# A change to a kernel

A Trainium2 kernel in raw Bass. Each change is traced through the code before it is run; then its result is given, and at the end why.

## The inputs

From the reference program:

~~~python
kernel_name = 'mk_decoder_preln_d1_seqx_r4_251c52'
~~~

The reference program's inputs, by name, type and shape:

~~~text
x: float32 [4, 1024, 256]
ctx_1024: float32 [4, 77, 256]
L0_attn_qkv_w: float32 [768, 256]
L0_attn_qkv_b: float32 [768]
L0_attn_proj_w: float32 [256, 256]
L0_attn_proj_b: float32 [256]
L0_xattn_Wk: float32 [256, 256]
L0_xattn_Wv: float32 [256, 256]
L0_xattn_bv: float32 [256]
L0_xattn_Wq: float32 [256, 256]
L0_xattn_bq: float32 [256]
L0_xattn_Wo: float32 [256, 256]
L0_xattn_bo: float32 [256]
L0_ffn_norm_weight: float32 [256]
L0_ffn_router_w: float32 [8, 256]
L0_ffn_router_b: float32 [8]
L0_ffn_fc1_w: float32 [8, 1024, 256]
L0_ffn_fc1_b: float32 [8, 1024]
L0_ffn_fc2_w: float32 [8, 256, 1024]
L0_ffn_fc2_b: float32 [8, 256]
~~~

## The kernel

This version passes the check below. Parts that the changes do not touch are left out, as marked.

~~~python
import numpy as np
from contextlib import ExitStack
import concourse.bass as bass
from concourse import mybir
from concourse.alu_op_type import AluOpType as ALU
ACT = mybir.ActivationFunctionType
AX = mybir.AxisListType
F32 = mybir.dt.float32
BF16 = mybir.dt.bfloat16
I32 = mybir.dt.int32
F32R = mybir.dt.float32r
P = 128
B, L, C = 4, 1024, 256
T = B * L
H, D = 16, 16
SK = 77
E, FF = 8, 1024
CAP = T // E
KC = C // P
CH = 512
NT = CH // P
G = 4
NG = H // G
KT = L // P
# ... lines 25 to 28 left out
VW = 32
EPS = 1e-5
MAGIC = float(0x5F3759DF)
CW = ("wp", "wk", "wv", "wq", "wo", "wr", "bp", "bo", "nw", "br", "bv", "bq")
class Chain:
    def __init__(self, eng, sem, base):
        self.eng, self.sem, self.base, self.n = eng, sem, base, 0
    def __call__(self, ins):
        ins.then_inc(self.sem, 1)
        self.n += 1
        self.eng.wait_ge(self.sem, self.base + self.n)
def turns(eng, turn, n):
    turn(0)
    with eng.Fori(1, n) as i:
# ... lines 43 to 50 left out
def rsqrt(v, step, y, x, t):
    guess(v, step, y, x, t)
    for _ in range(3):
        newton(v, step, y, x, t)
def statistics(v, step, x, st, mv, ve, scale=1.0, eps=EPS):
    for t in range(NT):
        ins = v.bn_stats(st[:, t, :], x[:, t, :])
        if t == NT - 1:
            step(ins)
    v.memset(ve, 0.0)
    for t in range(NT):
        ins = v.bn_aggr(mv[:, t, :], st[:, t, :])
# ... lines 63 to 69 stand in the diff
        sem = lambda n: ctx.enter_context(nc.semaphore(n))
# ... lines 71 to 103 stand in the diff
        s_pa = sem("a_leading_part")
        s_pb = sem("a_trailing_part")
        s_v0 = sem("a_v_filled")
        s_dch = sem("a_dve_step")
        s_pch = sem("a_pool_step")
        block = ctx.enter_context(nc.Block())
        def after(eng, s, n):
            if n > 0:
                eng.wait_ge(s, n)
        def store_v(sp, c):
            i, h = c // 2, c % 2
            sp.dma_start(vst[i][:, NT * h:NT * h + NT, :],
                         vsb[:, h].rearrange("p t h d -> p t (h d)")).then_inc(s_vs[h], 16)
        def store_qk(sp, c):
            i, h = c // 2, c % 2
            half = slice(CH * h, CH * h + CH)
            for f in range(4):
                for m in (1, 0):
                    dst = (qst, kst)[f // 2][i][8 * (f % 2):8 * (f % 2) + 8, 16 * m:16 * m + 16, half]
                    sp.dma_start(dst, parts[:, f, m, half].bitcast(F32)).then_inc(s_qs[h], 16)
        def last_stores(sp):
# ... lines 125 to 142 stand in the diff
                if c == J - 4:
                    for h in range(2):
                        sp.wait_ge(s_vs[h], 16)
                        sp.wait_ge(s_qs[h], 128)
                    sp.wait_ge(s_clear0, 4)
                if J - 4 <= c < J - 1:
                    load_group(sp, *group0, qst, kst, vst, 0, 0, part=c - J + 4)
        @block.scalar
# ... lines 151 to 168 stand in the diff
                    after(act, s_qs[c % 2], 128 * (c // 2))
                act.wait_ge(s_rt, n + 1)
                at = slice(CH * (c % 2) + P * t, CH * (c % 2) + P * t + P)
                nc.scalar.activation(parts[:, :, 0, at], ps[:, 6 + n % 2, :].rearrange("p (f n) -> p f n", f=4),
# ... lines 173 to 194 stand in the diff
        def _(dve):
            v = nc.vector
# ... lines 197 to 229 stand in the diff
                dve.wait_ge(s_pa, n + 1)
# ... lines 231 to 255 stand in the diff
            for n, a in enumerate(group0[:2]):
# ... lines 257 to 266 stand in the diff
                    ss = sn[:, n % KT, u::2].unsqueeze(1).to_broadcast([P, 2 * H, D // 2])
# ... lines 268 to 273 stand in the diff
        def _(pe):
            mm = nc.tensor.matmul
# ... lines 276 to 281 stand in the diff
                                  is_transpose=True, start=True, stop=True)
# ... lines 283 to 295 stand in the diff
                pe.wait_ge(s_rot, n + 1)
                after(pe, s_pb, n - 1)
                for f in range(4):
                    last = mm(ps[:, 6 + q, P * f:P * f + P], rot[:, c % 2, t, P * f:P * f + P], ident[:],
                              is_transpose=True, start=True, stop=True)
# ... lines 301 to 307 stand in the diff
                    project(NT * c + t)
                    if NT * c + t >= LAG:
                        rotated(NT * c + t - LAG)
                    if t == 1 and c + 1 < J:
# ... lines 312 to 317 stand in the diff
    for r in range(2):
        g.memset(a[HR * r + RZ:HR * r + HR, :, :].bitcast(F32), 0.0).then_inc(s, 1)
        pool.wait_ge(s, n + r + 1)
def load_group(sp, q, k, v, s_ld, qst, kst, vst, b, g, part=None):
    for s in range(2):
        if part not in (None, s):
            continue
        heads = slice(G * g + s, G * g + G, 2)
        for dst, src, runs in ((q, qst, ((0, 0, 16), (16, 0, 32))), (k, kst, ((0, 0, 32), (32, 0, 16)))):
            for to, lo, n in runs:
                sp.dma_start(dst[HR * s + to:HR * s + to + n, :, :].bitcast(F32),
                             src[b][heads][:, lo:lo + n, :].rearrange("h r n -> r h n")).then_inc(s_ld, 16)
    if part in (None, 2):
# ... lines 331 to 340 stand in the diff
    for n in ("b1", "b2", "w1", "w2"):
        if wait:
            wait(n)
        if n == "w1":
            sp.dma_start(ew[n][:], wts[n][e].rearrange("(k p) f -> p k f", p=P)).then_inc(s_ew[n], 16)
        elif n == "w2":
            sp.dma_start(ew[n][:], wts[n][e].rearrange("(f p) c -> p f c", p=P)).then_inc(s_ew[n], 16)
        elif n == "b1":
            sp.dma_start(ew[n][:, x], wts[n][e]).then_inc(s_ew[n][x], 16)
        else:
            sp.dma_start(ew[n][:, x], wts[n][e].partition_broadcast(P)).then_inc(s_ew[n][x], 16)
class Tail:
    def __init__(self, sb, sem, ost, dsum):
        self.ost, self.dsum = ost, dsum
        self.osb, self.rb, self.att = [sb(n, [P, 2, CH]) for n in ("b_out", "b_rec_spread", "b_att")]
        self.sT, self.rT = [sb(n, [P, 2, D]) for n in ("b_sums", "b_rec")]
# ... lines 357 to 359 left out
    def sums(self, sp, n, x):
        sp.wait_ge(self.s_oe, n + 1)
        for j in range(G):
            sp.dma_start(self.sT[VW * j:VW * j + VW, x, :], self.osb[VW * j + D:VW * j + D + 1, x, :])\
# ... lines 364 to 367 left out
    def spread(self, sp, n, x):
        sp.wait_ge(self.s_rec, n + 1)
        sp.dma_start(self.dsum[x].rearrange("j (p c) -> (j p) c", c=D), self.rT[:, x, :]).then_inc(self.s_ro, 16)
        sp.wait_ge(self.s_ro, 16 * n + 16)
        for j in range(G):
            sp.dma_start(self.rb[VW * j:VW * j + D, x, :], self.dsum[x][j:j + 1, :].to_broadcast([D, CH]))\
                .then_inc(self.s_rb, 16)
    def scale(self, pool, g, n, x, done):
# ... lines 376 to 385 left out
def attend(nc, ps, ident, group0, s_clear0, stores, last_stores, tail, cw, s_cw, wts, qst, kst, vst):
    ctx = ExitStack()
    with ctx:
        sb = lambda n, s, d=F32: ctx.enter_context(nc.sbuf_tensor(n, s, d))
        sem = lambda n: ctx.enter_context(nc.semaphore(n))
        two = lambda n: [sem(f"{n}0"), sem(f"{n}1")]
# ... lines 392 to 403 left out
        s_clear = [s_clear0] + [sem(f"b_pad_cleared{g}") for g in range(1, NG)]
        s_one = [sem(f"b_minus_rows_in{g}") for g in range(NG)]
        s_zero = sem("b_max_cleared")
        s_ld = [group0[3]] + [sem(f"b_loaded{g}") for g in range(1, NG)]
# ... lines 408 to 461 left out
        def _(sp):
            def rows(g, h):
# ... lines 464 to 469 left out
            def ones(g):
                sp.wait_ge(s_clear[g], 4)
                for s in range(2):
                    sp.dma_start(ks[g][HR * s + RS:HR * s + HR, :, :].bitcast(F32)
                                 .rearrange("r p (h c) -> r (p h) c", c=CH),
                                 minus[:].unsqueeze(1).to_broadcast([2, 2 * L // CH, CH])).then_inc(s_one[g], 16)
# ... lines 476 to 482 left out
            def body(i, first, last):
                n = before(i, first)
                for hg in range(NH):
# ... lines 486 to 493 left out
                    if not (last and hg == NH - 1):
                        sp.wait_ge(s_ra, n["rows"] + hg + 1)
# ... lines 496 to 505 left out
        def _(act):
            def take(m, x):
                act.wait_ge(s_pv, KT * (m + 1))
                if not (isinstance(m, int) and m < 2):
                    act.wait_ge(s_att, m - 1)
                nc.scalar.activation(osb[:, x, :], ps[:, PV, :], ACT.Copy).then_inc(s_oe, 1)
            def body(i, first, last):
                for hg in range(NH):
                    for kt in range(KT):
# ... lines 515 to 517 left out
                        for u in range(2):
# ... lines 519 to 521 left out
                            nc.scalar.activation(pr[:, S % NP, u], ps[:, 2 * u:2 * u + 2, :], ACT.Exp,
                                                 scale=D ** -0.5).then_inc(s_ex[u], 1)
# ... lines 524 to 526 left out
        def _(pool):
            g_ = nc.gpsimd
            def load(b, g):
                load_group(pool, qs[g], ks[g], vs[g], s_ld[g] if g else s_again, qst, kst, vst, b, g)
            g_.memset(minus[:], -1.0).then_inc(s_minus, 1)
            pool.wait_ge(s_minus, 1)
            for h in range(2):
                pool.wait_ge(stores[2][h], 16 * (B - 1))
                pool.wait_ge(stores[3][h], 128 * (B - 1))
# ... lines 536 to 566 left out
        def _(dve):
# ... lines 568 to 577 left out
            def rows(n, m, last):
# ... lines 579 to 582 left out
                v.tensor_tensor(mT[:, 1, :], rows_, mT[:, 0, :].bitcast(F32), ALU.subtract).then_inc(s_ra, 1)
# ... lines 584 to 609 left out
        def _(pe):
            def free(n, items, m):
                if m >= NR:
# ... lines 613 to 615 left out
                    else:
                        pe.wait_ge(s_ra, n["rows"] + count(lead, "rows"))
                elif "items" in n:
                    pe.wait_ge(s_mr, n["max"])
                    pe.wait_ge(s_ra, n["rows"])
            def maxima(k, n, items, m, last):
# ... lines 622 to 627 left out
                nc.tensor.matmul(ps[:, bank(last), :], qs[g][stack, p, at:at + P],
                                 ks[g][stack, p, CH * kh:CH * kh + CH], start=True, stop=True).then_inc(s_mm, 1)
            def rows(hg, n, items, m, last):
# ... lines 631 to 702 left out
def cross_attend(nc, ps, ident, tail, cw, s_w, ew, s_ew, sums, s_sum, lg, x, ost, wts, out, xrow):
    ctx = ExitStack()
    with ctx:
        sb = lambda n, s, d=F32: ctx.enter_context(nc.sbuf_tensor(n, s, d))
        sem = lambda n: ctx.enter_context(nc.semaphore(n))
        two = lambda n: [sem(f"{n}0"), sem(f"{n}1")]
        wp, wk, wv, wq, wo, wr, bp, bo, nw, br, bv, bq = [cw[n] for n in CW]
        J = 2 * B
        NS = J + 2
# ... lines 712 to 715 left out
        ones = sb("c_ones", [P, P])
# ... lines 717 to 730 left out
        xn = sb("c_xn", [P, 2, NT, C])
        z = sb("c_z", [P, 2, NT, C])
        attT = sb("c_attT", [P, 2, KC, CH])
        xnT = sb("c_xnT", [P, KC, CH])
        pT = sb("c_probsT", [SK, CH])
        st = sb("c_st", [P, 2 * NT, 6])
        mv = sb("c_mv", [P, NS, 2 * NT, 2])
        ve, rs, nm = [sb(f"c_{n}", [P, NS, 2 * NT]) for n in ("ve", "rs", "nm")]
        tm = sb("c_tm", [P, 2 * NT])
# ... lines 740 to 777 left out
        def after(eng, s, n):
            if n > 0:
                eng.wait_ge(s, n)
        @block.sync
        def _(sp):
            def load(j):
                b, q = j // 2, j % 2
                after(sp, s_m1, 2 * j - 2)
                if j == J - 2:
                    for h in range(2):
                        sp.wait_ge(tail.s_os[h], 16 * G * B * NG)
                sp.dma_start(attT[:, q], ost[b][q].rearrange("k p n -> p k n")).then_inc(s_at[q], 16)
                after(sp, s_xb, j - 1)
                sp.dma_start(xs[:, q], x[b, q].rearrange("t p c -> p t c")).then_inc(s_xi[q], 16)
            sp.dma_start(cT[:], wts["ctxT"]).then_inc(s_cx, 16)
            load(0)
            load(1)
            tail.sums(sp, LAST, 1)
            tail.spread(sp, LAST, 1)
            load_expert(sp, ew, s_ew, wts, 0, 0)
            for n in range(2):
                sp.dma_start(sums[n][:], wts[("blk", "low")[n]]).then_inc(s_sum, 16)
            tail.store(sp, LAST, B - 1, NG - 1, 1)
            for s in range(NS + 1):
                if s + 2 < J:
                    load(s + 2)
# ... lines 804 to 814 left out
        @block.scalar
        def _(act):
            copy = lambda o, a, **k: nc.scalar.activation(o, a, ACT.Copy, **k)
            def normalise(o, a, n, m, s):
                for t in range(NT):
                    u = NT * m + t
# ... lines 821 to 827 stand in the diff
            for e in range(KC):
                act.wait_ge(s_vp, e + 1)
                nc.scalar.activation(vp[:, e, :], ps[:, 2 + e, 0:ALLK], ACT.Identity, bias=bv[:, e:e + 1])\
                    .then_inc(s_vpe, 1)
            for k in range(KC):
                act.wait_ge(s_kq, k + 1)
                copy(kqw[:, :, k, 0:SK], ps[:, 6 + k, 0:ALLK].rearrange("p (b n) -> p b n", b=B), scale=C ** -0.5)\
# ... lines 835 to 837 left out
            copy(cb[:, :, 0:SK], ps[:, 0, 0:ALLK].rearrange("p (b n) -> p b n", b=B), scale=C ** -0.5)
            copy(csum[:], ps[:, 0, ALLK:ALLK + E]).then_inc(s_kqe, 1)
            def fold_values():
                for c in range(KC):
                    act.wait_ge(s_vt, c + 1)
                    nc.scalar.activation(voT[:, c, :], ps[:, 2 + c, 0:ALLK], ACT.Identity, bias=bo[:, c:c + 1])\
                        .then_inc(s_vte, 1)
                for g in range(2):
                    act.wait_ge(s_vo, g + 1)
                    copy(vo[:, 2 * g:2 * g + 2, :], ps[0:SK, (3, 7)[g], :].rearrange("p (b c) -> p b c", c=C))\
                        .then_inc(s_voe, 1)
                act.wait_ge(s_vo, 3)
                copy(vw[:], ps[0:SK, 2, 0:B * E].rearrange("p (b e) -> p b e", e=E)).then_inc(s_voe, 1)
            for s in range(NS + 1):
                if 0 <= s - 2 < J:
                    act.wait_ge(s_tp, s - 1)
                    copy(pT[:], ps[0:SK, 2, :]).then_inc(s_tpe, 1)
                if 0 <= s - 1 < J:
                    j = s - 1
                    act.wait_ge(s_st, s)
                    normalise(xn[:, j % 2], x1[:, j % 3], j, 0, s_na)
                if 0 <= s - 1 < J:
                    act.wait_ge(s_tn, s)
                    for k in range(KC):
                        last = copy(xnT[:, k, :], ps[:, k, :])
# ... lines 863 to 865 left out
                if 0 <= s - 3:
                    j = s - 3
                    act.wait_ge(s_st, s)
                    after(act, s_sr[j % 2], 16 * (j // 2))
                    normalise(z[:, j % 2], x2[:, j % 2], j + 2, 1, s_nb)
                if 0 <= s - 1 < J:
                    j = s - 1
                    act.wait_ge(s_mx, s)
                    for t in range(NT):
                        last = nc.scalar.activation(pe_[:, j % 2, t, :], sc[:, j, t, 0:SK], ACT.Exp,
                                                    bias=mx[:, j % 2, t:t + 1])
                    last.then_inc(s_ex, 1)
        @block.gpsimd
# ... lines 879 to 885 stand in the diff
                g.tensor_tensor(xb[:, j % 2], xs[:, j % 2], bp[:].unsqueeze(1).to_broadcast([P, NT, C]), ALU.add)\
                    .then_inc(s_xb, 1)
            bias(0)
            bias(1)
            tail.scale(pool, g, LAST, 1, NG * B)
            for j in range(2, J):
                bias(j)
        @block.vector
        def _(dve):
            v = nc.vector
            chain = Chain(dve, s_ch, 0)
# ... lines 897 to 903 stand in the diff
            v.tensor_copy(kqw[:, :, :, SK:SW], wrn[:].unsqueeze(1).to_broadcast([P, B, KC, E])).then_inc(s_set, 1)
            dve.wait_ge(s_one, 1)
            for k in range(KC):
                ins = v.tensor_scalar(bqb[:, k, :], ones[:], bq[:, k:k + 1], None, ALU.mult)
            ins.then_inc(s_set, 1)
            dve.wait_ge(s_set, 4)
# ... lines 910 to 916 left out
            def moments(m, a):
                for t in range(NT):
                    ins = v.bn_stats(st[:, NT * m + t, :], a[:, t, :])
                return ins
            def probabilities(j):
                x = j % 2
                dve.wait_ge(s_ex, j + 1)
                chain(v.tensor_reduce(sm[:, x], pe_[:, x], AX.X, ALU.add))
                chain(v.reciprocal(rc[:, x], sm[:, x]))
                v.tensor_tensor(pn[:, x], pe_[:, x], rc[:, x].unsqueeze(2).to_broadcast([P, NT, SK]),
                                ALU.mult).then_inc(s_pn, 1)
            for s in range(NS):
                first, second = s < J, 0 <= s - 2
                if first:
                    dve.wait_ge(s_xb, s + 1)
                    residual(s_m1, s_m1e, s, (4, 5), xb[:, s % 2], x1[:, s % 3])
                    ins = moments(0, x1[:, s % 3])
                if second:
                    j = s - 2
                    after(dve, s_so[j % 2], 16 * (j // 2))
                    after(dve, s_nb, j - 1)
                    residual(s_m2, s_m2e, j, (3, 7), x1[:, j % 3], x2[:, j % 2])
                    ins = moments(1, x2[:, j % 2])
                chain(ins)
                u = slice(0 if first else NT, 2 * NT if second else NT)
                for t in range(u.start, u.stop):
                    ins = v.bn_aggr(mv[:, s, t, :], st[:, t, :])
                chain(ins)
# ... lines 945 to 953 left out
                if 0 <= s - 1 < J:
# ... lines 955 to 958 left out
                    v.tensor_tensor(sc[:, j, :, 0:w], ps[:, 6, 0:NT * SZ].rearrange("p (t n) -> p t n", t=NT)[:, :, 0:w],
                                    cb[:, j // 2, 0:w].unsqueeze(1).to_broadcast([P, NT, w]), ALU.add).then_inc(s_sce, 1)
                    dve.wait_ge(s_sce, s)
                    v.tensor_reduce(mx[:, j % 2], sc[:, j, :, 0:SK], AX.X, ALU.max, negate=True).then_inc(s_mx, 1)
                newton(v, chain, *root)
                if 0 <= s - 1 < J:
                    probabilities(s - 1)
                newton(v, chain, *root)
                v.scalar_tensor_tensor(nm[:, s, u], mv[:, s, u, 0], -1.0, rs[:, s, u], ALU.mult, ALU.mult)\
                    .then_inc(s_st, 1)
            dve.wait_ge(s_sc, J + 1)
            ones_, twos = slice(0, NT), slice(NT, 2 * NT)
            v.tensor_copy(sc[:, J, :, SW:SZ], ps[:, 6, 0:NT * SZ].rearrange("p (t n) -> p t n", t=NT)[:, :, SW:SZ])
            v.tensor_tensor(ru[:], ve[:, 0:J, ones_], rs[:, 0:J, ones_], ALU.mult)
            chain(v.tensor_tensor(dm[:], mv[:, 0:J, ones_, 0], mv[:, 2:NS, twos, 0], ALU.subtract))
            over = lambda a: a.unsqueeze(3).to_broadcast([P, J, NT, E])
            v.tensor_tensor(lb[:], over(dm[:]), csum[:].unsqueeze(1).unsqueeze(1).to_broadcast([P, J, NT, E]), ALU.mult)
            chain(v.tensor_tensor(la[:], sc[:, 0:J, :, SK:SW], over(ru[:]), ALU.mult))
            chain(v.tensor_tensor(lb[:], lb[:], sc[:, 1:J + 1, :, SW:SZ], ALU.add))
            chain(v.tensor_tensor(la[:], la[:], lb[:], ALU.add))
            chain(v.tensor_tensor(la[:], la[:], over(rs[:, 2:NS, twos]), ALU.mult))
            v.tensor_tensor(lg[:].rearrange("p (j t) e -> p j t e", t=NT), la[:],
                            br[:].unsqueeze(1).unsqueeze(1).to_broadcast([P, J, NT, E]), ALU.add)
        @block.tensor
        def _(pe):
            mm = nc.tensor.matmul
            def product(o, ops):
                for m, (a, b) in enumerate(ops):
                    last = mm(o, a, b, start=(m == 0), stop=(m == len(ops) - 1))
                return last
            def project(j):
                q = j % 2
                pe.wait_ge(s_at[q], 16 * (j // 2) + 16)
                for t in range(NT):
                    if t % 2 == 0:
                        after(pe, s_m1e, 2 * j - 1 + t // 2)
                    last = product(ps[:, 4 + t // 2, C * (t % 2):C * (t % 2) + C],
# ... lines 996 to 1002 stand in the diff
            project(0)
            for e in range(KC):
                product(ps[:, 2 + e, 0:ALLK], [(wv[:, k, P * e:P * e + P], cT[:, k, :]) for k in range(KC)])\
                    .then_inc(s_vp, 1)
            pe.wait_ge(s_kpe, KC)
            for c in range(KC):
                product(ps[:, 6 + c, 0:ALLK], [(wq[:, k, P * c:P * c + P], kp[:, k, :]) for k in range(KC)])\
# ... lines 1010 to 1012 left out
            product(ps[:, 0, ALLK:ALLK + E], [(ones[:], wrn[:, k, :]) for k in range(KC)]).then_inc(s_kq, 1)
            def fold_values():
                pe.wait_ge(s_vpe, KC)
                for c in range(KC):
                    product(ps[:, 2 + c, 0:ALLK], [(wo[:, k, P * c:P * c + P], vp[:, k, :]) for k in range(KC)])\
                        .then_inc(s_vt, 1)
                pe.wait_ge(s_vte, KC)
                for b in range(B):
                    for c in range(KC):
                        last = mm(ps[0:SK, (3, 7)[b // 2], C * (b % 2) + P * c:C * (b % 2) + P * c + P],
                                  voT[:, c, SK * b:SK * b + SK], ident[:], is_transpose=True, start=True, stop=True)
# ... lines 1024 to 1029 left out
            for s in range(NS):
                if 0 <= s - 2 < J:
                    pe.wait_ge(s_pn, s - 1)
                    after(pe, s_tpe, s - 2)
                    for t in range(NT):
                        last = mm(ps[0:SK, 2, P * t:P * t + P], pn[:, s % 2, t, :], ident[:],
# ... lines 1036 to 1038 left out
                if 0 <= s - 2 < J:
                    j = s - 2
                    pe.wait_ge(s_tpe, s - 1)
                    for t in range(NT):
                        if t % 2 == 0:
                            after(pe, s_m2e, 2 * j - 1 + t // 2)
# ... lines 1045 to 1079 left out
def experts(nc, ps, ident, ew, s_w, sums, s_in, lg, nw, xrow, wts, out):
    ctx = ExitStack()
    with ctx:
        sb = lambda n, s, d=F32: ctx.enter_context(nc.sbuf_tensor(n, s, d))
        sem = lambda n: ctx.enter_context(nc.semaphore(n))
        two = lambda n: [sem(f"{n}0"), sem(f"{n}1")]
        NTT = T // P
# ... lines 1087 to 1134 left out
        wr = sb("d_wr", [P, E * NTT])
# ... lines 1136 to 1147 left out
        xh, xl = [sb(f"e_xT{n}", [P, KC, CAP], F32R) for n in ("h", "l")]
# ... lines 1149 to 1180 left out
        s_xh = sem("e_xT_leading_ready")
# ... lines 1182 to 1198 left out
        def _(sp):
            def turn(i):
                for x in range(2):
# ... lines 1202 to 1208 left out
                    load_expert(sp, ew, s_w, wts, n + 1, 1 - x, lambda kind: waits[kind]())
# ... lines 1210 to 1214 left out
        def _(act):
# ... lines 1216 to 1219 left out
            def split_w1(n):
                act.wait_ge(s_w["w1"], 16 * n + 16)
# ... lines 1222 to 1226 left out
            def split_w2(n, x, last):
                act.wait_ge(s_w["w2"], 16 * n + 16)
                if not (isinstance(n, int) and n < 2):
                    act.wait_ge(s_f2, 2 * n - 2)
                nc.scalar.activation(w2h[:, x], w2[:], ACT.Copy).then_inc(s_w2h, 1)
            def rows(n):
# ... lines 1233 to 1235 left out
                last.then_inc(s_xh, 1)
# ... lines 1237 to 1239 left out
            def body(i, last):
                for x in range(2):
                    n = 2 * i + x
                    act.wait_ge(s_w["b1"][x], 16 * i + 16)
                    if not (isinstance(n, int) and n == 0):
                        act.wait_ge(s_f2, 2 * n)
                    for f in range(FT):
# ... lines 1247 to 1250 left out
                        nc.scalar.activation(hf[:, f % NH, :], ps[:, UP[f % len(UP)], :], ACT.Gelu,
                                             bias=b1[:, x, f:f + 1]).then_inc(s_h, 1)
# ... lines 1253 to 1294 left out
        def _(dve):
# ... lines 1296 to 1308 left out
            v.tensor_tensor(z[:], lg[:], mx[:].unsqueeze(2).to_broadcast([P, NTT, E]), ALU.subtract).then_inc(s_z, 1)
# ... lines 1310 to 1435 left out
            def rows(n):
                dve.wait_ge(s_xh, n + 1)
# ... lines 1438 to 1450 left out
            def body(i, last):
                for x in range(2):
# ... lines 1453 to 1457 left out
                    for f in range(FT):
                        dve.wait_ge(s_h, FT * n + f + 1)
                        v.tensor_tensor(hl[:, f, :], hf[:, f % NH, :], hh[:, f, :], ALU.subtract).then_inc(s_hl, 1)
                        if start and f == 0:
                            dve.wait_ge(s_w2h, 1)
                            v.tensor_tensor(w2l[:, 0], w2[:], w2h[:, 0], ALU.subtract).then_inc(s_w2l, 1)
# ... lines 1464 to 1483 left out
                    dve.wait_ge(s_w["b2"][x], 16 * i + 16)
                    for h in range(2):
                        dve.wait_ge(s_f2, 2 * n + h + 1)
                        dve.wait_ge(s_y, CT * n)
                        v.tensor_tensor(yb[:, 2 * h:2 * h + 2, :],
                                        ps[:, 5 + h, :].rearrange("p (t c) -> p t c", c=C),
                                        b2[:, x, :].unsqueeze(1).to_broadcast([P, 2, C]), ALU.add).then_inc(s_yb, 1)
                        if more and h == 0:
                            dve.wait_ge(s_w2h, n + 2)
                            v.tensor_tensor(w2l[:, 1 - x], w2[:], w2h[:, 1 - x], ALU.subtract).then_inc(s_w2l, 1)
# ... lines 1494 to 1496 left out
        def _(pe):
            mm = nc.tensor.matmul
# ... lines 1499 to 1505 left out
            for k in range(BITS // 2):
                pe.wait_ge(s_cnt, k + 1)
                mm(ps[:, 1, 0:3], blkb[:], cnt[:], start=True, stop=True).then_inc(s_tot, 1)
            pe.wait_ge(s_tie, 1)
            mm(ps[:, 1, 4:5], blkb[:], above[:], start=True, stop=True)
            mm(ps[:, 1, 6:7], lowb[:], run[:, 2 * P - 1:2 * P], start=True, stop=True).then_inc(s_tit, 1)
            pe.wait_ge(s_sel, 1)
            mm(ps[:, 1, 8:9], lowb[:], run[:, 2 * P - 1:2 * P], start=True, stop=True).then_inc(s_set, 1)
# ... lines 1514 to 1534 left out
            def rows(i, x):
# ... lines 1536 to 1550 left out
            def body(i, last):
                for x in range(2):
# ... lines 1553 to 1556 left out
                    for f in range(FT):
# ... lines 1558 to 1560 left out
                        product(ps[:, UP[f % len(UP)], :], [(a[:, k, units], b[:, k, :]) for k in range(KC)
                                                      for a, b in ((w1h, xh), (w1h, xl), (w1l, xh))]).then_inc(s_f1, 1)
# ... lines 1563 to 1575 left out
                    for h in range(2):
                        if not (isinstance(n, int) and n == 0):
                            pe.wait_ge(s_yb, 2 * n + h - 1)
                        for t in range(2):
                            if h == 1 and t == 1 and more:
                                if x == 0:
                                    rows(i, 1)
                                else:
                                    rows(i + 1, 0)
                            tokens = slice(P * (2 * h + t), P * (2 * h + t) + P)
# ... lines 1586 to 1593 left out
_INS = ["x", "ctx_1024", "L0_attn_qkv_w", "L0_attn_qkv_b", "L0_attn_proj_w", "L0_attn_proj_b", "L0_xattn_Wk",
# ... lines 1595 to 1597 left out
def program(nc, a, out):
    scratch = lambda n, s, d=F32: nc.dram_tensor(n, s, d).ap()
    qst = scratch("q_stacks", (B, H, 32, L))
    kst = scratch("k_stacks", (B, H, 32, L))
    vst = scratch("v_tiles", (B, P, KT, H * VW))
    ost = scratch("attended", (B, 2, KC, P, CH))
    dsum = scratch("reciprocals", (2, G, CH))
    xrow = scratch("rows", (B, 2, NT, P, C))
    tiles = "(b h t p) c -> b h t p c"
    x5 = a["x"].rearrange(tiles, b=B, h=2, t=NT)
    out5 = out.rearrange(tiles, b=B, h=2, t=NT)
    shapes = {"wr": [P, KC, E], "br": [P, E], "bv": [P, KC], "bq": [P, KC], "bo": [P, KC], "nw": [P, KC], "bp": [P, C]}
    shapes.update({n: [P, KC, C] for n in ("wp", "wk", "wv", "wq", "wo")})
    with ExitStack() as ctx:
        hold = lambda n, s, d=F32, c=ctx: c.enter_context(nc.sbuf_tensor(n, s, d))
        signal = lambda n: ctx.enter_context(nc.semaphore(n))
        ps = ctx.enter_context(nc.psum_tensor("banks", [P, 8, 512], F32))
        ident = hold("ident", [P, P])
        cw = {n: hold(f"c_{n}", shapes[n]) for n in CW}
        s_id, s_ld0, s_cw, s_sum = [signal(n) for n in ("ident_in", "group0_loaded", "c_weights_in", "sums_in")]
        s_ew = {n: signal(f"e_{n}_in") for n in ("w1", "w2")}
        s_ew.update({n: [signal(f"e_{n}_in{x}") for x in range(2)] for n in ("b1", "b2")})
        tail = Tail(hold, signal, ost, dsum)
        with ExitStack() as early:
            group0 = (hold("b_q0", [P, 2, L], F32R, early), hold("b_k0", [P, 2, L], F32R, early),
                      hold("b_v0", [P, KT, G, VW], F32, early), s_ld0)
# ... lines 1624 to 1631 stand in the diff
        ew = {"w1": hold("e_w1", [P, KC, FF]), "w2": hold("e_w2", [P, FF // P, C]),
              "b1": hold("e_b1", [P, 2, FF // P]), "b2": hold("e_b2", [P, 2, C])}
        cross_attend(nc, ps, ident, tail, cw, s_cw, ew, s_ew, sums, s_sum, lg, x5, ost, a, out5, xrow)
        experts(nc, ps, ident, ew, s_ew, sums, s_sum, lg, cw["nw"], xrow.rearrange("b h t p c -> (b h t p) c"), a, out)
def kernel(**inputs):
    import concourse.bacc as bacc
    from concourse.bass_utils import run_bass_kernel_spmd
    v = {n: np.asarray(inputs[n]) for n in _INS}
    pieces = lambda m: m.reshape(KC, P, m.shape[-1]).transpose(1, 0, 2)
    inv = (np.float32(1.0) / np.float32(10000.0) ** (np.arange(0, D, 2, dtype=np.float32) / np.float32(D))).astype(np.float32)
    ang = np.arange(L, dtype=np.float32)[:, None] * inv[None, :]
    ang = np.concatenate([ang, ang], axis=-1)
    sign = np.where(np.arange(D) % 2 == 0, -1.0, 1.0)
    table = lambda m: m.astype(np.float32).reshape(KT, P, D).transpose(1, 0, 2)
    e16 = np.arange(P) // 16
# ... lines 1647 to 1653 stand in the diff
        "low": (same & (np.arange(P)[:, None] < np.arange(P)[None, :])).astype(np.float32),
        "ctxT": v["ctx_1024"].transpose(2, 0, 1).reshape(KC, P, B * SK).transpose(1, 0, 2),
        "wp": v["L0_attn_proj_w"].T, "bp": v["L0_attn_proj_b"],
        "wk": v["L0_xattn_Wk"].T, "wv": v["L0_xattn_Wv"].T, "wq": v["L0_xattn_Wq"], "wo": v["L0_xattn_Wo"].T,
        "bv": v["L0_xattn_bv"].reshape(KC, P).T, "bq": v["L0_xattn_bq"].reshape(KC, P).T, "bo": v["L0_xattn_bo"].reshape(KC, P).T,
        "nw": v["L0_ffn_norm_weight"].reshape(KC, P).T, "wr": v["L0_ffn_router_w"].T, "br": v["L0_ffn_router_b"],
        "w1": v["L0_ffn_fc1_w"].transpose(0, 2, 1), "w2": v["L0_ffn_fc2_w"].transpose(0, 2, 1),
        "b1": v["L0_ffn_fc1_b"].reshape(E, FF // P, P).transpose(0, 2, 1), "b2": v["L0_ffn_fc2_b"],
# ... lines 1662 to 1668 left out
    out = nc.dram_tensor("out_x", (T, C), F32, kind="ExternalOutput").ap()
    program(nc, a, out)
    r = run_bass_kernel_spmd(nc, [feeds], core_ids=[0])
    return r.results[0]["out_x"].reshape(B, L, C)
~~~

## The check

Each version is built for the chip and then run in the instruction-level simulator with its race detector on. The run must end, and the outputs must be finite and agree with the reference within bounds. A version can fail by a data race, a semaphore race, a deadlock, NaN or inf, wrong values, a read of memory that it has not written, or a refusal by the build. The simulator fills memory that was never written with NaN and refuses most reads of bytes that still belong to an earlier tile.

## Change 1, to the kernel above

~~~diff
--- before.py
+++ after.py
@@ -63,7 +63,7 @@
         if t == NT - 1:
             step(ins)
     step(v.tensor_scalar(ve, mv[:, :, 1], scale, eps, ALU.mult, ALU.add))
-def project_qkv(nc, ps, ident, s_id, group0, s_clear0, stores, x, wqkv, bqkv, cos, sin, ident_in, qst, kst, vst):
+def project_qkv(nc, ps, ident, s_id, group0, s_clear0, stores, cw, x, wts, qst, kst, vst):
     ctx = ExitStack()
     with ctx:
         sb = lambda n, s, d=F32: ctx.enter_context(nc.sbuf_tensor(n, s, d))
@@ -71,33 +71,44 @@
         two = lambda n: [sem(f"{n}0"), sem(f"{n}1")]
         J = 2 * B
         LAG = 3
+        NX = 4
         w = sb("a_w", [P, KC, 3 * C])
-        bias = sb("a_bias", [P, 3 * C])
+        wh, wl = [sb(f"a_w_{n}", [P, KC, 3 * C], F32R) for n in ("leading", "trailing")]
+        bias = sb("a_bias", [2, 2 * C])
+        bh = sb("a_bias_leading", [2, 2 * C], F32R)
+        rows = sb("a_bias_rows", [2, 2 * C], F32R)
+        sign = sb("a_bias_sign", [2, 1])
+        ones = sb("a_ones", [P, P], F32R)
+        bv = sb("a_bias_v", [P, KC])
+        bvb = sb("a_bias_v_spread", [P, KC, P])
         cs = sb("a_cos", [P, KT, D])
         sn = sb("a_sin", [P, KT, D])
-        xin = sb("a_x", [P, 2, NT, C])
+        xin = sb("a_x", [P, NX, NT, C])
         st = sb("a_st", [P, 2, NT, 6])
-        mv = sb("a_mv", [P, 2, NT, 2])
-        ve = sb("a_ve", [P, 2, NT])
-        rs = sb("a_rs", [P, 2, NT])
-        tm = sb("a_tm", [P, 2, NT])
-        nm = sb("a_nm", [P, 2, NT])
+        mv = sb("a_mv", [P, NX, NT, 2])
+        ve, rs, tm, nm = [sb(f"a_{n}", [P, NX, NT]) for n in ("ve", "rs", "tm", "nm")]
         xn = sb("a_xn", [P, 2, NT, C])
-        xnT = sb("a_xnT", [P, 2, KC, CH])
+        xh, xl = [sb(f"a_xnT_{n}", [P, 2, KC, CH], F32R) for n in ("leading", "trailing")]
         qk = sb("a_qk", [P, 2, 2 * C])
         t1 = sb("a_t1", [P, 2, 2 * C])
         t2 = sb("a_t2", [P, 2, 2 * C])
         rot = sb("a_rot", [P, 2, NT, 2 * C])
         parts, vsb, s_vs, s_qs = stores
         s_w = sem("a_weights_in")
-        s_x = two("a_x_in")
+        s_tab = sem("a_tables_in")
+        s_wp = sem("a_next_weights_in")
+        s_x = [sem(f"a_x_in{n}") for n in range(NX)]
+        s_wh, s_wl = sem("a_weights_leading"), sem("a_weights_trailing")
+        s_bias = sem("a_bias_step")
+        s_bp = sem("a_bias_v_product")
         s_stat = sem("a_stats_ready")
         s_xn = sem("a_xn_ready")
         s_xT = sem("a_xn_transposed")
+        s_xh = sem("a_xnT_leading_ready")
         s_xe = sem("a_xnT_ready")
         s_qk = sem("a_qkv_product")
-        s_qke = sem("a_qkv_taken")
-        s_qb = sem("a_qk_biased")
+        s_qc = sem("a_qk_copied")
+        s_vc = sem("a_v_copied")
         s_t1 = sem("a_cos_part")
         s_rot = sem("a_rotated")
         s_rt = sem("a_rot_transposed")
@@ -125,18 +136,23 @@
             store_v(sp, J - 1)
             store_qk(sp, J - 1)
         def load(eng, c):
-            eng.dma_start(xin[:, c % 2], x[c // 2, c % 2].rearrange("t p c -> p t c")).then_inc(s_x[c % 2], 16)
+            eng.dma_start(xin[:, c % NX], x[c // 2, c % 2].rearrange("t p c -> p t c")).then_inc(s_x[c % NX], 16)
         @block.sync
         def _(sp):
             load(sp, 0)
-            sp.dma_start(ident[:], ident_in).then_inc(s_id, 16)
+            sp.dma_start(w[:], wts["wqkv"]).then_inc(s_w, 16)
+            sp.dma_start(ident[:], wts["ident"]).then_inc(s_id, 16)
             load(sp, 1)
-            sp.dma_start(w[:], wqkv).then_inc(s_w, 16)
-            sp.dma_start(bias[:], bqkv.partition_broadcast(P)).then_inc(s_w, 16)
-            sp.dma_start(cs[:], cos).then_inc(s_w, 16)
-            sp.dma_start(sn[:], sin).then_inc(s_w, 16)
+            sp.dma_start(bias[:], wts["bqkv"][0:2 * C].partition_broadcast(2)).then_inc(s_tab, 16)
+            sp.dma_start(cs[:], wts["cos"]).then_inc(s_tab, 16)
+            sp.dma_start(sn[:], wts["sin"]).then_inc(s_tab, 16)
+            load(sp, 2)
+            load(sp, 3)
+            sp.dma_start(cw["wp"][:], wts["wp"].rearrange("(k p) n -> p k n", p=P)).then_inc(s_wp, 16)
+            sp.dma_start(cw["bp"][:], wts["bp"].partition_broadcast(P)).then_inc(s_wp, 16)
+            sp.dma_start(bv[:], wts["bvqkv"]).then_inc(s_wp, 16)
             for c in range(1, J):
-                sp.wait_ge(s_qke, NT * c)
+                sp.wait_ge(s_vc, NT * c)
                 store_v(sp, c - 1)
                 sp.wait_ge(s_pb, NT * c)
                 store_qk(sp, c - 1)
@@ -151,18 +167,28 @@
         def _(act):
             def normalise(c):
                 h = c % 2
-                act.wait_ge(s_stat, c + 1)
+                act.wait_ge(s_stat, c + 1 if c < 2 else 2 + c // 2)
                 after(act, s_xT, c - 1)
                 for t in range(NT):
-                    last = nc.scalar.activation(xn[:, h, t, :], xin[:, h, t, :], ACT.Identity,
-                                                bias=nm[:, h, t:t + 1], scale=rs[:, h, t:t + 1])
+                    last = nc.scalar.activation(xn[:, h, t, :], xin[:, c % NX, t, :], ACT.Identity,
+                                                bias=nm[:, c % NX, t:t + 1], scale=rs[:, c % NX, t:t + 1])
                 last.then_inc(s_xn, 1)
             def take(c):
                 act.wait_ge(s_xT, c + 1)
                 after(act, s_qk, NT * c - NT)
                 for k in range(KC):
-                    last = nc.scalar.activation(xnT[:, c % 2, k, :], ps[:, k, :], ACT.Copy)
-                last.then_inc(s_xe, 1)
+                    last = nc.scalar.activation(xh[:, c % 2, k, :], ps[:, k, :], ACT.Copy)
+                last.then_inc(s_xh, 1)
+            def copy(n):
+                c, t, q = n // NT, n % NT, n % 2
+                act.wait_ge(s_qk, n + 1)
+                after(act, s_rot, n - 1)
+                nc.scalar.activation(qk[:, q, :], ps[:, 2 + q, :], ACT.Copy).then_inc(s_qc, 1)
+                if t == 0:
+                    act.wait_ge(s_v0, 2)
+                    after(act, s_vs[c % 2], 16 * (c // 2))
+                nc.scalar.activation(vsb[:, c % 2, t, :, 0:D], ps[:, 4 + q, 0:C].rearrange("p (h d) -> p h d", d=D),
+                                     ACT.Copy).then_inc(s_vc, 1)
             def split(n):
                 c, t = n // NT, n % NT
                 if t == 0:
@@ -173,22 +199,25 @@
                                      ACT.Copy).then_inc(s_pa, 1)
             def refill(c):
                 if c < J:
-                    act.wait_ge(s_xn, c - 1)
+                    act.wait_ge(s_xn, c - NX + 1)
                     load(act, c)
+            act.wait_ge(s_w, 16)
+            nc.scalar.activation(wh[:], w[:], ACT.Copy).then_inc(s_wh, 1)
             normalise(0)
-            refill(2)
+            refill(NX)
             take(0)
             normalise(1)
-            refill(3)
+            refill(NX + 1)
             for c in range(J):
                 for t in range(NT):
+                    copy(NT * c + t)
                     if NT * c + t >= LAG:
                         split(NT * c + t - LAG)
                     if t == 1 and c + 1 < J:
                         take(c + 1)
                 if c + 2 < J:
                     normalise(c + 2)
-                    refill(c + 4)
+                    refill(c + 2 + NX)
             for n in range(NT * J - LAG, NT * J):
                 split(n)
         @block.vector
@@ -197,33 +226,31 @@
             chain = Chain(dve, s_dch, 0)
             def moments(c):
                 h = c % 2
-                dve.wait_ge(s_x[h], 16 * (c // 2) + 16)
-                after(dve, s_xn, c - 1)
+                dve.wait_ge(s_x[c % NX], 16 * (c // NX) + 16)
                 for t in range(NT):
-                    ins = v.bn_stats(st[:, h, t, :], xin[:, h, t, :])
+                    ins = v.bn_stats(st[:, h, t, :], xin[:, c % NX, t, :])
                 chain(ins)
                 for t in range(NT):
-                    ins = v.bn_aggr(mv[:, h, t, :], st[:, h, t, :])
+                    ins = v.bn_aggr(mv[:, c % NX, t, :], st[:, h, t, :])
                 chain(ins)
-            def spread(c):
-                h = c % 2
-                chain(v.tensor_scalar(ve[:, h], mv[:, h, :, 1], 1.0, EPS, ALU.mult, ALU.add))
-                rsqrt(v, chain, rs[:, h], ve[:, h], tm[:, h])
-                v.scalar_tensor_tensor(nm[:, h], mv[:, h, :, 0], -1.0, rs[:, h], ALU.mult, ALU.mult).then_inc(s_stat, 1)
+            def spread(c, n):
+                u = slice(c % NX, c % NX + n)
+                after(dve, s_xn, c - NX + n)
+                chain(v.tensor_scalar(ve[:, u], mv[:, u, :, 1], 1.0, EPS, ALU.mult, ALU.add))
+                rsqrt(v, chain, rs[:, u], ve[:, u], tm[:, u])
+                v.scalar_tensor_tensor(nm[:, u], mv[:, u, :, 0], -1.0, rs[:, u], ALU.mult, ALU.mult).then_inc(s_stat, 1)
+            def trailing(c):
+                dve.wait_ge(s_xh, c + 1)
+                for k in range(KC):
+                    last = v.tensor_tensor(xl[:, c % 2, k, :], ps[:, k, :], xh[:, c % 2, k, :].bitcast(F32), ALU.subtract)
+                last.then_inc(s_xe, 1)
             def rotate(n):
                 c, t, q = n // NT, n % NT, n % 2
-                h = c % 2
-                dve.wait_ge(s_qk, n + 1)
+                dve.wait_ge(s_qc, n + 1)
                 after(dve, s_rot, n - 1)
-                if t == 0:
-                    after(dve, s_vs[h], 16 * (c // 2))
-                v.tensor_tensor(qk[:, q, :], ps[:, 2 + q, :], bias[:, 0:2 * C], ALU.add).then_inc(s_qb, 1)
-                v.tensor_tensor(vsb[:, h, t, :, 0:D], ps[:, 4 + q, 0:C].rearrange("p (h d) -> p h d", d=D),
-                                bias[:, 2 * C:3 * C].rearrange("p (h d) -> p h d", d=D), ALU.add).then_inc(s_qke, 1)
-                dve.wait_ge(s_qb, n + 1)
                 v.tensor_tensor(t1[:, q, :].rearrange("p (h d) -> p h d", d=D),
-                                qk[:, q, :].rearrange("p (h d) -> p h d", d=D),
-                                cs[:, 4 * h + t, :].unsqueeze(1).to_broadcast([P, 2 * H, D]), ALU.mult)\
+                                ps[:, 2 + q, :].rearrange("p (h d) -> p h d", d=D),
+                                cs[:, n % KT, :].unsqueeze(1).to_broadcast([P, 2 * H, D]), ALU.mult)\
                     .then_inc(s_t1, 1)
             def split(n):
                 c, t = n // NT, n % NT
@@ -231,25 +258,42 @@
                 at = slice(CH * (c % 2) + P * t, CH * (c % 2) + P * t + P)
                 v.tensor_tensor(parts[:, :, 1, at], ps[:, 6 + n % 2, :].rearrange("p (f n) -> p f n", f=4),
                                 parts[:, :, 0, at], ALU.subtract).then_inc(s_pb, 1)
-            for c in range(2):
-                moments(c)
-                spread(c)
+            moments(0)
+            spread(0, 1)
+            moments(1)
+            spread(1, 1)
+            v.memset(ones[:].bitcast(F32), 1.0)
+            v.memset(sign[:], -1.0).then_inc(s_bias, 1)
+            dve.wait_ge(s_bias, 1)
+            v.memset(sign[0:1], 0.0)
+            dve.wait_ge(s_tab, 48)
+            v.tensor_copy(bh[:], bias[:]).then_inc(s_bias, 1)
+            dve.wait_ge(s_bias, 2)
+            v.scalar_tensor_tensor(rows[:], bh[:].bitcast(F32), sign[:, 0:1], bias[:], ALU.mult, ALU.add).then_inc(s_bias, 1)
+            trailing(0)
             v.memset(vsb[:], 0.0).then_inc(s_v0, 1)
             dve.wait_ge(s_v0, 1)
             v.memset(vsb[:, :, :, :, D:D + 1], 1.0).then_inc(s_v0, 1)
-            dve.wait_ge(s_v0, 2)
-            dve.wait_ge(s_w, 64)
             for c in range(J):
                 for t in range(NT):
                     rotate(NT * c + t)
                     if NT * c + t >= LAG:
                         split(NT * c + t - LAG)
-                    if t == 1 and c + 2 < J:
-                        moments(c + 2)
-                    if t == 2 and c + 2 < J:
-                        spread(c + 2)
+                    if t == 2 and c + 1 < J:
+                        trailing(c + 1)
+                    if c % 2 == 0 and c + 2 < J:
+                        if t in (0, 1):
+                            moments(c + 2 + t)
+                        if t == 1:
+                            spread(c + 2, 2)
+            dve.wait_ge(s_wp, 48)
+            for k in range(KC):
+                last = v.tensor_scalar(bvb[:, k, :], ones[:].bitcast(F32), bv[:, k:k + 1], None, ALU.mult)
+            last.then_inc(s_bias, 1)
             for n in range(NT * J - LAG, NT * J):
                 split(n)
+            dve.wait_ge(s_bp, 1)
+            v.tensor_tensor(cw["bp"][:], ps[:, 2, 0:C], cw["bp"][:], ALU.add)
         @block.gpsimd
         def _(pool):
             g = nc.gpsimd
@@ -257,10 +301,14 @@
                 if n:
                     pool.wait_ge(s_stat, 2)
                 clear_pad(g, pool, a, s_clear0, 2 * n)
-            pool.wait_ge(s_w, 64)
+                if n == 0:
+                    pool.wait_ge(s_wh, 1)
+                    g.tensor_tensor(wl[:], w[:], wh[:].bitcast(F32), ALU.subtract).then_inc(s_wl, 1)
+                    pool.wait_ge(s_wl, 1)
+            pool.wait_ge(s_tab, 48)
             for n in range(NT * J):
                 c, t, q = n // NT, n % NT, n % 2
-                pool.wait_ge(s_t1, n + 1)
+                pool.wait_ge(s_qc, n + 1)
                 src = qk[:, q, :].rearrange("p (h j u) -> p h j u", j=D // 2, u=2)
                 dst = t2[:, q, :].rearrange("p (h j u) -> p h j u", j=D // 2, u=2)
                 for u in range(2):
@@ -268,6 +316,7 @@
                     ins = g.tensor_tensor(dst[:, :, :, u], src[:, :, :, 1 - u], ss, ALU.mult)
                 ins.then_inc(s_pch, 1)
                 pool.wait_ge(s_pch, n + 1)
+                pool.wait_ge(s_t1, n + 1)
                 after(pool, s_rt, n - 2 * NT + 1)
                 g.tensor_tensor(rot[:, c % 2, t, :], t1[:, q, :], t2[:, q, :], ALU.add).then_inc(s_rot, 1)
         @block.tensor
@@ -276,6 +325,7 @@
             def transposes(c):
                 pe.wait_ge(s_xn, c + 1)
                 after(pe, s_xe, c)
+                after(pe, s_xh, c)
                 for k in range(KC):
                     for t in range(NT):
                         last = mm(ps[:, k, P * t:P * t + P], xn[:, c % 2, t, P * k:P * k + P], ident[:],
@@ -283,13 +333,15 @@
                 last.then_inc(s_xT, 1)
             def project(n):
                 c, t, q = n // NT, n % NT, n % 2
-                after(pe, s_qke, n - 1)
-                for k in range(KC):
-                    mm(ps[:, 2 + q, :], xnT[:, c % 2, k, P * t:P * t + P], w[:, k, 0:2 * C],
-                       start=(k == 0), stop=(k == KC - 1))
-                for k in range(KC):
-                    last = mm(ps[:, 4 + q, 0:C], xnT[:, c % 2, k, P * t:P * t + P], w[:, k, 2 * C:3 * C],
-                              start=(k == 0), stop=(k == KC - 1))
+                after(pe, s_vc, n - 1)
+                after(pe, s_t1, n - 1)
+                h, l = [a[:, c % 2, :, P * t:P * t + P] for a in (xh, xl)]
+                products = [(a[:, k, :], m, k) for k in range(KC) for a, m in ((h, wh), (h, wl), (l, wh))]
+                mm(ps[:, 2 + q, :], ones[0:2, :], rows[:], start=True, stop=False)
+                for m, (a, b, k) in enumerate(products):
+                    mm(ps[:, 2 + q, :], a, b[:, k, 0:2 * C], start=False, stop=(m == len(products) - 1))
+                for m, (a, b, k) in enumerate(products):
+                    last = mm(ps[:, 4 + q, 0:C], a, b[:, k, 2 * C:3 * C], start=(m == 0), stop=(m == len(products) - 1))
                 last.then_inc(s_qk, 1)
             def rotated(n):
                 c, t, q = n // NT, n % NT, n % 2
@@ -301,7 +353,9 @@
                 last.then_inc(s_rt, 1)
             pe.wait_ge(s_id, 16)
             transposes(0)
-            pe.wait_ge(s_w, 64)
+            pe.wait_ge(s_wl, 1)
+            pe.wait_ge(s_wh, 1)
+            pe.wait_ge(s_bias, 3)
             for c in range(J):
                 pe.wait_ge(s_xe, c + 1)
                 for t in range(NT):
@@ -312,6 +366,12 @@
                         transposes(c + 1)
             for n in range(NT * J - LAG, NT * J):
                 rotated(n)
+            pe.wait_ge(s_bias, 4)
+            pe.wait_ge(s_t1, NT * J)
+            pe.wait_ge(s_qc, NT * J)
+            for k in range(KC):
+                last = mm(ps[:, 2, 0:C], bvb[:, k, :], cw["wp"][:, k, :], start=(k == 0), stop=(k == KC - 1))
+            last.then_inc(s_bp, 1)
     return last_stores
 LD = 9 * 16
 def clear_pad(g, pool, a, s, n):
@@ -331,10 +391,9 @@
         sp.dma_start(v[:].rearrange("p t h d -> p t (h d)"),
                      vst[b][:, :, G * VW * g:G * VW * g + G * VW]).then_inc(s_ld, 16)
 def load_context_weights(sp, cw, s_cw, wts):
-    for n in ("wp", "wk", "wv", "wq", "wo", "wr"):
+    for n in ("wk", "wv", "wq", "wo", "wr"):
         sp.dma_start(cw[n][:], wts[n].rearrange("(k p) n -> p k n", p=P)).then_inc(s_cw, 16)
-    for n in ("bp", "br"):
-        sp.dma_start(cw[n][:], wts[n].partition_broadcast(P)).then_inc(s_cw, 16)
+    sp.dma_start(cw["br"][:], wts["br"].partition_broadcast(P)).then_inc(s_cw, 16)
     for n in ("bv", "bq", "bo", "nw"):
         sp.dma_start(cw[n][:], wts[n]).then_inc(s_cw, 16)
 def load_expert(sp, ew, s_ew, wts, e, x, wait=None):
@@ -821,7 +880,7 @@
                     last = nc.scalar.activation(o[:, t, :], a[:, t, :], ACT.Identity,
                                                 bias=nm[:, n, u:u + 1], scale=rs[:, n, u:u + 1])
                 last.then_inc(s, 1)
-            act.wait_ge(s_w, 12 * 16)
+            act.wait_ge(s_w, 10 * 16)
             for e in range(KC):
                 act.wait_ge(s_kp, e + 1)
                 copy(kp[:, e, :], ps[:, e, 0:ALLK]).then_inc(s_kpe, 1)
@@ -879,7 +938,7 @@
         def _(pool):
             g = nc.gpsimd
             g.memset(ones[:], 1.0).then_inc(s_one, 1)
-            pool.wait_ge(s_w, 12 * 16)
+            pool.wait_ge(s_w, 10 * 16)
             def bias(j):
                 pool.wait_ge(s_xi[j % 2], 16 * (j // 2) + 16)
                 after(pool, s_m1e, 2 * j - 2)
@@ -897,7 +956,7 @@
             v.memset(cb[:], 0.0).then_inc(s_set, 1)
             v.memset(eps[:, 0], EPS)
             v.memset(eps[:, 1], EPS * EPS).then_inc(s_set, 1)
-            dve.wait_ge(s_w, 12 * 16)
+            dve.wait_ge(s_w, 10 * 16)
             for k in range(KC):
                 ins = v.tensor_scalar(wrn[:, k, :], wr[:, k, :], nw[:, k:k + 1], None, ALU.mult)
             chain(ins)
@@ -996,7 +1055,7 @@
                                    [(attT[:, q, k, P * t:P * t + P], wp[:, k, :]) for k in range(KC)])
                     if t % 2:
                         last.then_inc(s_m1, 1)
-            pe.wait_ge(s_w, 12 * 16)
+            pe.wait_ge(s_w, 10 * 16)
             pe.wait_ge(s_cx, 16)
             for e in range(KC):
                 product(ps[:, e, 0:ALLK], [(wk[:, k, P * e:P * e + P], cT[:, k, :]) for k in range(KC)]).then_inc(s_kp, 1)
@@ -1624,8 +1683,7 @@
             s_clear0 = signal("group0_pad_cleared")
             stores = (hold("a_parts", [P, 4, 2, L], F32R, early), hold("a_v", [P, 2, NT, H, VW], F32, early),
                       [signal(f"a_v_stored{h}") for h in range(2)], [signal(f"a_qk_stored{h}") for h in range(2)])
-            last_stores = project_qkv(nc, ps, ident, s_id, group0, s_clear0, stores, x5, a["wqkv"], a["bqkv"], a["cos"], a["sin"], a["ident"],
-                        qst, kst, vst)
+            last_stores = project_qkv(nc, ps, ident, s_id, group0, s_clear0, stores, cw, x5, a, qst, kst, vst)
             attend(nc, ps, ident, group0, s_clear0, stores, last_stores, tail, cw, s_cw, a, qst, kst, vst)
         lg = hold("logits", [P, T // P, E])
         sums = [hold(n, [P, P]) for n in ("same_expert", "same_expert_before")]
@@ -1647,7 +1705,7 @@
     same = e16[:, None] == e16[None, :]
     arrays = {
         "x": v["x"].reshape(T, C),
-        "wqkv": pieces(v["L0_attn_qkv_w"].T), "bqkv": v["L0_attn_qkv_b"],
+        "wqkv": pieces(v["L0_attn_qkv_w"].T), "bqkv": v["L0_attn_qkv_b"], "bvqkv": v["L0_attn_qkv_b"][2 * C:].reshape(KC, P).T,
         "cos": table(np.cos(ang.astype(np.float64))), "sin": table(np.sin(ang.astype(np.float64)) * sign),
         "ident": np.eye(P, dtype=np.float32),
         "blk": same.astype(np.float32),
~~~

### Trace

1. Hunks in order.
- Signature now takes `cw`, `wts`.
- New tiles `wh`, `wl`, `bh`, `rows`, `ones`, `xh`, `xl` (F32R) and `sign`, `bv`, `bvb`; `xin`, `mv`, `ve`, `rs`, `tm` and `nm` get 4 slots; new semaphores.
- Sync: loads 0–3, `s_w` only for `w`, `s_tab` 48, `s_wp` 48; stores wait on `s_vc`.
- Scalar: new `s_stat` counts; `take` writes `xh`; `copy` reads banks 2+q and 4+q; `wh`; refill depth 4.
- Vector: `spread(c, n)`, `trailing`, `rotate` reads bank 2+q, bias-row setup, `bvb`, final add into `cw["bp"]`.
- Pool: `wl`; waits `s_qc`, then `s_t1`.
- Tensor: split-precision products, bias matmul, `bvb @ wp` into bank 2.
- Context weights drop from 12 DMAs to 10, four waits follow; call site; `bvqkv`.

2. `sign`, on the vector engine, in order:
- A: `v.memset(sign[:], -1.0).then_inc(s_bias, 1)`
- `dve.wait_ge(s_bias, 1)`
- B: `v.memset(sign[0:1], 0.0)`, no increment
- `dve.wait_ge(s_tab, 48)`
- C: `v.tensor_copy(bh[:], bias[:]).then_inc(s_bias, 1)`
- `dve.wait_ge(s_bias, 2)`
- D: `scalar_tensor_tensor(rows[:], bh, sign[:, 0:1], bias, ...)`

Is B ordered before D reads `sign` as a pointer scalar? D waits for C, which follows B on the same queue. The Trainium skill ("VectorE: DVE Perf Modes") says a same-engine read-after-write is unsafe between consecutive instructions, and that a semaphore or one intervening instruction removes the hazard. Both stand here. A against B is closed by the wait on 1. Values: row 0 is `bh*0 + bias`, rounded to F32R; row 1 is `bias - bh`. Their sum through `ones[0:2]` is the bias.

3. `ones`: `v.memset(ones[:].bitcast(F32), 1.0)` carries no increment. PE reads it after `pe.wait_ge(s_bias, 3)`, raised by D, a later vector instruction with two semaphore waits in between; the chain of step 2 covers it. The `bvb` read comes many chained waits later.

4. Bank 2+q, readers now: scalar `copy(n)` and vector `rotate(n)`. `rotate` starts with `dve.wait_ge(s_qc, n + 1)`, raised by the scalar copy of that bank, so the two readers never overlap. PE rewrites it in `project(n)` after `s_t1 >= n-1` and `s_vc >= n-1`. For n=2, these are `t1` of tile 0 and the V copy of tile 0, which follows the qk copy of tile 0. For n=31 the counts are 30. Bank 4+q has one reader, covered by `s_vc`. Closed.

5. Banks 0–1: `take(c)` on scalar, then `trailing(c)` after `s_xh >= c+1`. `transposes(c+1)` waits for `s_xe >= c+1` and `s_xh >= c+1`. `xh` slot c%2 is overwritten after `s_qk >= 4c-4`: for c=2 that is 4, all products of chunk 0. The reader `trailing(c-2)` is covered by way of `s_xT`. `xl` inherits the same cover through `s_xh`. Ordered.

6. `s_stat` counts: `spread(0,1)` gives 1, `spread(1,1)` gives 2, `spread(2,2)` 3, `spread(4,2)` 4, `spread(6,2)` 5. `normalise` waits for 1, 2, then `2 + c//2`: c=2,3 give 3; c=4,5 give 4; c=6,7 give 5. These agree.

7. Statistics slots. `moments` lost `after(dve, s_xn, c - 1)`. It writes `st` and `mv`, which only the vector engine reads, under `chain`. `rs` and `nm` are read by scalar. `spread(4,2)` waits for `s_xn >= 2` (slots 0,1) and `spread(6,2)` for `s_xn >= 4` (slots 2,3). Both are correct. `moments(4)` overwrites `mv` slot 0, last read by the unchained `nm` instruction of `spread(0,1)`, with chained waits in between. Closed.

8. `xin` refills. `refill(4)` waits for `s_xn >= 1`, `refill(5)` for 2, `refill(6)` for 3, `refill(7)` for 4; c=8 and above are skipped. `normalise(c)` implies `moments(c)` through `s_stat`. Each `s_x[slot]` gets 16, then 32, one DMA in flight at a time, since the second load follows the consumption of the first. `moments(4)` waits for 32 on slot 0.

9. Deadlock, chunk 0.
- Scalar: `wh`, normalise(0), take(0), normalise(1), copy(0).
- Vector: trailing(0) needs take(0), which needs transposes(0), which needs only `s_xn` and `s_id`.
- PE then waits for `s_wl` (pool, after the first `clear_pad` and `s_wh`), `s_bias >= 3` and `s_xe >= 1`; all are raised before the vector loop.
- PE runs project(0), project(1), transposes(1).
- Scalar runs copy(0), copy(1), take(1), copy(2). copy(2) needs `s_rot >= 1`, from pool after rotate(0).
- Vector runs rotate(2), trailing(1), rotate(3), split(0).
- split(0) needs rotated(0), issued after project(3), which needs only `s_t1 >= 2` and `s_vc >= 2`.
No cycle appears.

10. Later trips. At c=2, t=0 vector `moments(4)` needs refill(4), issued in the prologue. At t=1, `spread(4,2)` needs `s_xn >= 2`, long met. At c=4, `moments(7)` needs refill(7), issued at the end of scalar chunk 1. `copy` at t=0, c=2 needs `s_vs[0] >= 16`, stored after `s_vc >= 4`. All advance.

11. `qk`, `t1`, `t2` slots. `copy(n)` waits for `s_rot >= n-1`, pool's last use of tile n-2. `rotate` keeps the same wait for `t1`. Pool adds after `s_pch` and `s_t1 >= n+1`. `vsb` memsets precede the scalar writes through `s_v0 >= 2`. `cs` index `n % KT` equals the former `4*h + t`. The `cs` and `sn` loads are covered by `s_tab >= 48` on vector and pool.

12. Tail. `bvb` follows `s_wp >= 48`, three DMAs, full count, and raises `s_bias` to 4. PE waits for 4, `s_t1 >= 32` and `s_qc >= 32` before writing bank 2; `wp` is covered through the same chain. Its first matmul has `start=True`. The vector add waits for `s_bp`. Is folding valid? Softmax rows sum to 1, so the V bias passes through as `bv @ wp`; `bvb[p,k,m] = bv[128k+p]` matches the `(k p)` layout of `wp`. The add has no increment and is read two blocks later; the passing `lg` write relies on block ends likewise, and the block-end ordering itself is not printed.

13. Context count: 5 + 1 + 4 = 10 DMAs, 160, matching all four waits. The call in `attend` is left out.

14. Space, per partition: `wh`, `wl` add 12 KiB, `xin` 8 KiB, `xh`/`xl` 4 KiB net, about 6 KiB of small tiles; roughly 30 KiB growth. Summing the printed tiles gives about 150 KiB, short of 208.

15. Operands. Each new vector instruction has at most one PSUM input; pool touches none. F32R outputs from scalar and vector occur in the passing code (`parts`, `xh`). New forms are a pool write of F32R (`wl`), an F32R operand `ones` written through an F32 bitcast memset (like the pads in `clear_pad`), and a K=2 matmul opening a group continued with K=128. That bias matmul occupies the first row group of the array, which the following matmuls also use, and it covers 128 partitions and 512 columns, setting every bit. Whether the build accepts a pool F32R output, the Trainium skill does not say.

16. Weighing. No certain fault is found. The residual risks, in order: a build refusal of the F32R forms in step 15, a race report on the increment-free memsets of steps 2–3, rounding loss in the split products. The riskiest new access is the second reader of bank 2+q in `rotate`, closed by `dve.wait_ge(s_qc, n + 1)`. The version is expected to pass.

Verdict before the run: it passes the check (chance of passing: 62 in 100).

### Result

The version passed the check. It also gave the right result on a Trainium2 chip.

## Why change 1 passed

A near version failed with a data race:

~~~text
PsumBankConflict: PSUM bank conflict (core 0): Activation READ(banks) and the earlier DVE READ(banks) both use PSUM bank 2, partitions 0-31, and nothing orders them: the earlier instruction is DVE instruction #52 and engine Activation is only synchronized with DVE instructions through #49.
Prior Instruction I-542 : DVE TensorTensor wait:S[a_qkv_product]>=1 out=[dt.float32@a_t1_set:[[1024, 128], [1, 512]]] in=[dt.float32@banks_set+1024:[[4096, 128], [1, 512]], dt.float32@a_cos_set:[[128, 128], [0, 32], [1, 16]]] op=AluOpType.mult  update:S[a_cos_part]++1
[cut]
~~~

From that version to this one:

~~~diff
--- before.py
+++ after.py
@@ -247,5 +247,5 @@
             def rotate(n):
                 c, t, q = n // NT, n % NT, n % 2
-                dve.wait_ge(s_qk, n + 1)
+                dve.wait_ge(s_qc, n + 1)
                 after(dve, s_rot, n - 1)
                 v.tensor_tensor(t1[:, q, :].rearrange("p (h d) -> p h d", d=D),
~~~

The weak place is PSUM bank 2+q, which now has two readers on different engines: the scalar Copy `qk[:, q, :]` from `ps[:, 2 + q, :]` in `copy`, and the vector multiply into `t1` in `rotate`. The deciding rule stands in the Trainium skill ("PSUM — Partial Sum Buffer"): two engines on one bank and quadrant at once collide, reads against reads included. The message applies the same rule.

The line that keeps it right is `dve.wait_ge(s_qc, n + 1)` in `rotate`. The scalar Copy raises `s_qc` itself, so the vector read starts after that read completes. The reuse at tile n+2 is ordered through PE, which waits for `s_t1` and `s_vc`.

The near version waited on `s_qk` instead, so both engines were released by the same matmul. Its message names bank 2, partitions 0-31, and I-542, the vector multiply with `wait:S[a_qkv_product]>=1` writing `a_t1`: `rotate(0)`. The Activation read is likely the first Copy of `copy(0)`. The kernel before the change had that same `s_qk` wait in `rotate`, and was safe because only the vector engine read bank 2+q in `project_qkv`.

The trace in hindsight. Step 4 decided it, closing the second reader of bank 2+q with the `s_qc` wait; step 16 ranked it riskiest.

Step 14 has three wrong figures. "`xh`/`xl` 4 KiB net": `xnT` was 2·2·512·4 = 8 KiB, and `xh` plus `xl` are 16 KiB, so 8 KiB net. The new small tiles do add about 6 KiB while `bias` shrinks 1 KiB, so growth totals about 33 KiB, not "roughly 30". The printed tiles live in `project_qkv` sum to about 187 KiB, not "about 150", which is still short of 208. Step 3 counts "two semaphore waits" between the `ones` memset and D; the code has three.

Step 12 rested on a block-end ordering that is not printed, and step 13 on left-out lines. The build accepted step 15's F32R forms, no race was reported on the memsets of steps 2–3, and the chip run gave right values.

To carry over. When a change gives a PSUM bank a second reading engine, check that the two reads are ordered, as here by one reader waiting on a semaphore raised by the other's read, or through another engine that has waited for it; both waiting only on the same producing matmul leaves the two reads unordered.
